# A change to a kernel

A Trainium2 kernel in raw Bass. Each change is traced through the code before it is run; then its result is given, and at the end why.

## The inputs

From the reference program:

~~~python
kernel_name = 'mk_adj_preln_d2_adj_r2_85e8ca'
~~~

The reference program's inputs, by name, type and shape:

~~~text
x: float32 [32, 256, 256]
adj: float32 [32, 256, 256]
L0_gnn_W: float32 [256, 512]
L1_gnn_W1: float32 [512, 256]
L1_gnn_b1: float32 [512]
L1_gnn_gamma: float32 [512]
L1_gnn_beta: float32 [512]
L1_gnn_W2: float32 [256, 512]
L1_gnn_b2: float32 [256]
~~~

## The kernel

This version passes the check below.

~~~python
from contextlib import ExitStack
import concourse.bass as bass
from concourse import mybir
ALU = mybir.AluOpType
ACT = mybir.ActivationFunctionType
F32 = mybir.dt.float32
F32R = mybir.dt.float32r
P = 128
EPS_LN = 1e-5
EPS_DEG = 1e-6
SPREAD_FROM = 3
TINY = 1.1754944e-38
class Graph:
    def __init__(self, round_, off, total):
        self.round, self.off, self.total = round_, off, total
        self.slot, self.slot4 = off % 2, off % 4
        self.exists = not isinstance(round_, int) or 0 <= off < total
    def plus(self, n):
        return Graph(self.round, self.off + n, self.total)
    def index(self):
        return self.round * 4 + self.off
    def count(self, per, part=None):
        return self.round * (4 * per) + (per * self.off + (per if part is None else part))
    def dma_count(self):
        return self.round * 32 + 16 * (self.off // 2 + 1)
    def x_count(self):
        return self.round * 16 + 16 * (self.off // 4 + 1)
    def spread_count(self):
        return self.round * 32 + 16 * ((self.off - 1) // 2)
def gnn_two_layers_kernel(nc, x, xT, adjT, WabT, W1T, b1, gamma, beta, W2T, b2, out):
    B, N, F = x.shape
    O2 = WabT.shape[1]
    HID = W1T.shape[1]
    NC, HC = N // P, HID // P
    assert N == F == 2 * P and O2 == 2 * F and HID == 4 * P and B % 2 == 0
    x_v = x.rearrange("b (c p) f -> b p c f", p=P)
    xT_v = xT.rearrange("b (c p) n -> b p c n", p=P)
    adjT_v = adjT.rearrange("b (c p) n -> b p c n", p=P)
    out_v = out.rearrange("b (c p) f -> b p c f", p=P)
    mean_rows = [nc.dram_tensor(f"mean_rows{i}", [N], F32, kind="Internal").ap() for i in range(2)]
    with ExitStack() as ctx:
        def sb(name, shape, dt=F32):
            return ctx.enter_context(nc.sbuf_tensor(name, shape, dt))
        def sem(name):
            return ctx.enter_context(nc.semaphore(name))
        ident = sb("ident", [P, P])
        ones = sb("ones", [P, P])
        per_hidden = sb("per_hidden", [P, P])
        neg_half, neg_one, eps_ln = (sb(n, [P, NC]) for n in ("neg_half", "neg_one", "eps_ln"))
        WabT_raw = sb("WabT_raw", [P, NC, O2])
        W1T_raw = sb("W1T_raw", [P, NC, HID])
        W2T_raw = sb("W2T_raw", [P, HC, F])
        gamma_s = sb("gamma_s", [P, HC])
        beta_s = sb("beta_s", [P, HC])
        W2g = sb("W2g", [P, HC, F])
        gamma_n, w2_mean = sb("gamma_n", [P, HC]), sb("w2_mean", [P, F])
        W2c = sb("W2c", [P, HC, F])
        Wab_hi, Wab_lo = sb("Wab_hi", [P, NC, O2], F32R), sb("Wab_lo", [P, NC, O2], F32R)
        W1_hi, W1_lo = sb("W1_hi", [P, NC, HID], F32R), sb("W1_lo", [P, NC, HID], F32R)
        W2_hi, W2_lo = sb("W2_hi", [P, HC, F], F32R), sb("W2_lo", [P, HC, F], F32R)
        b1_bc = sb("b1_bc", [P, HID])
        b2_bc = sb("b2_bc", [P, NC, F])
        cb_bc = sb("cb_bc", [P, F])
        x_s = [sb(f"x_s{i}", [P, NC, F]) for i in range(4)]
        adjT_s = [sb(f"adjT_s{i}", [P, NC, N]) for i in range(2)]
        adj_hi, adj_lo = sb("adj_hi", [P, NC, N], F32R), sb("adj_lo", [P, NC, N], F32R)
        stats1, mv1 = sb("stats1", [P, NC, 6]), [sb(f"mv1_{i}", [P, NC, 2]) for i in range(2)]
        mean_bc = [sb(f"mean_bc{i}", [P, N]) for i in range(2)]
        ve1 = sb("ve1", [P, NC])
        rstd1 = [sb(f"rstd1_{i}", [P, NC]) for i in range(2)]
        xT_s = [sb(f"xT_s{i}", [P, NC, N]) for i in range(2)]
        zT = sb("zT", [P, NC, N])
        hT_hi = [sb(f"hT_hi{i}", [P, NC, N], F32R) for i in range(2)]
        hT_lo = [sb(f"hT_lo{i}", [P, NC, N], F32R) for i in range(2)]
        V_hi, V_lo = sb("V_hi", [P, NC, F + 2], F32R), sb("V_lo", [P, NC, F], F32R)
        Q1 = sb("Q1", [P, NC, F])
        deg, rdeg = sb("deg", [P, NC]), sb("rdeg", [P, NC])
        agg = sb("agg", [P, NC, F])
        x1 = sb("x1", [P, NC, F])
        stats2, mv2 = sb("stats2", [P, NC, 6]), sb("mv2", [P, NC, 2])
        ve2, nm2, rstd2, nmr2 = (sb(n, [P, NC]) for n in ("ve2", "nm2", "rstd2", "nmr2"))
        h2 = sb("h2", [P, NC, F])
        h2_hi, h2_lo = sb("h2_hi", [P, NC, F], F32R), sb("h2_lo", [P, NC, F], F32R)
        HT = sb("HT", [P, NC, N], F32R)
        cnt, cnt1, Be, Be_lo = (sb(n, [P, NC]) for n in ("cnt", "cnt1", "Be", "Be_lo"))
        Be_hi = sb("Be_hi", [P, NC], F32R)
        B_hi, B_lo = sb("B_hi", [P, NC, N + 2], F32R), sb("B_lo", [P, NC, N + 2], F32R)
        A_hi = [sb(f"A_hi{i}", [P, NC, N], F32R) for i in range(4)]
        A_lo = [sb(f"A_lo{i}", [P, NC, N], F32R) for i in range(4)]
        D, Drec = sb("D", [P, NC]), sb("Drec", [P, NC])
        Dn = [sb(f"Dn{i}", [P, NC]) for i in range(2)]
        uT_hi, uT_lo = sb("uT_hi", [P, NC, N], F32R), sb("uT_lo", [P, NC, N], F32R)
        g = sb("g", [P, NC, HID])
        gsum, nmean3, var3 = (sb(n, [P, NC]) for n in ("gsum", "nmean3", "var3"))
        squares = sb("squares", [P, NC, HID])
        ve3, rstd3 = sb("ve3", [P, NC]), sb("rstd3", [P, NC])
        gT_hi, gT_lo = sb("gT_hi", [P, NC, HC, P], F32R), sb("gT_lo", [P, NC, HC, P], F32R)
        q = sb("q", [P, NC, F])
        q_hi, q_lo = sb("q_hi", [P, NC, F], F32R), sb("q_lo", [P, NC, F], F32R)
        y = [sb(f"y{i}", [P, NC, F]) for i in range(2)]
        bank = [ctx.enter_context(nc.psum_tensor(f"bank{i}", [P, 512], F32)) for i in range(8)]
        def chunks(t):
            return t[:, :].rearrange("p (c n) -> p c n", c=NC)
        ps_uT, ps_y = chunks(bank[0]), chunks(bank[5])
        ps_mean1 = [bank[i][:, 0:N] for i in (6, 0, 2)]
        ps_R = [bank[1], bank[2]]
        ps_A = [bank[4], bank[7]]
        ps_w1 = [bank[5], bank[6]]
        ps_gT = [bank[c][:, :].rearrange("p (o n) -> p o n", o=HC) for c in (0, 1)]
        ps_q = [bank[7], bank[6]]
        ps_mean, ps_cb = bank[6][:, 0:F], bank[4][:, 0:F]
        def ps_QV(g):
            return [bank[3], bank[5]] if isinstance(g.round, int) and g.off == 1 else [bank[2], bank[3]]
        w1_loaded, w2_loaded, rows_loaded = map(sem, ("w1_loaded", "w2_loaded", "rows_loaded"))
        wab_loaded = [sem(f"wab_loaded{i}") for i in range(NC)]
        x_loaded = [sem(f"x_loaded{i}") for i in range(4)]
        mean_stored = [sem(f"mean_stored{i}") for i in range(2)]
        mean_spread = [sem(f"mean_spread{i}") for i in range(2)]
        xT_loaded = [sem(f"xT_loaded{i}") for i in range(2)]
        adj_loaded = [sem(f"adj_loaded{i}") for i in range(2)]
        y_stored = [sem(f"y_stored{i}") for i in range(2)]
        names = ("const_zeroed const_ready "
                 "wab_hi_ready wab_ready w1_hi_ready w1_ready w2_scaled w2_sums_ready w2_centred cb_summed cb_ready w2_mean_ready w2g_ready w2_hi_ready w2_ready "
                 "mean1_ready QV_ready R_ready A_ready uT_ready w1out_ready gT_ready q_ready y_ready "
                 "adj_hi_ready QV_copied uT_hi_ready B_hi_ready g_ready hT_hi_ready gT_hi_ready A_hi_ready "
                 "h2_ready q_hi_ready "
                 "V_lo_ready stats1_ready mv1_ready uT_lo_ready HT_ready cnt1_ready Be_ready Be_hi_ready Be_lo_ready y_done conv1_ready "
                 "B_lo_ready nmean3_ready var3_ready deg_ready rdeg_ready agg_ready gT_lo_ready x1_ready "
                 "stats2_ready mv2_ready hT_lo_ready A_lo_ready Drec_ready Dn_ready h2_hi_ready qf_ready "
                 "adj_lo_ready w_lo_ready ve1_ready rstd1_ready zT_ready ve3_ready rstd3_ready ve2_ready rstd2_ready "
                 "norm2_ready x1b_ready h2_lo_ready q_lo_ready ypart_ready").split()
        s = {n: sem(n) for n in names}
        (const_zeroed, const_ready,
         wab_hi_ready, wab_ready, w1_hi_ready, w1_ready, w2_scaled, w2_sums_ready, w2_centred, cb_summed, cb_ready, w2_mean_ready, w2g_ready, w2_hi_ready, w2_ready,
         mean1_ready, QV_ready, R_ready, A_ready, uT_ready, w1out_ready, gT_ready, q_ready, y_ready,
         adj_hi_ready, QV_copied, uT_hi_ready, B_hi_ready, g_ready, hT_hi_ready, gT_hi_ready, A_hi_ready,
         h2_ready, q_hi_ready,
         V_lo_ready, stats1_ready, mv1_ready, uT_lo_ready, HT_ready, cnt1_ready, Be_ready, Be_hi_ready, Be_lo_ready, y_done, conv1_ready,
         B_lo_ready, nmean3_ready, var3_ready, deg_ready, rdeg_ready, agg_ready, gT_lo_ready, x1_ready,
         stats2_ready, mv2_ready, hT_lo_ready, A_lo_ready, Drec_ready, Dn_ready, h2_hi_ready, qf_ready,
         adj_lo_ready, w_lo_ready, ve1_ready, rstd1_ready, zT_ready, ve3_ready, rstd3_ready, ve2_ready, rstd2_ready,
         norm2_ready, x1b_ready, h2_lo_ready, q_lo_ready, ypart_ready) = (s[n] for n in names)
        LOOP_FROM, LOOP_ROUNDS = 1, (B - 5) // 4
        def run(eng, step, fill):
            for part in fill:
                part()
            with eng.Fori(0, LOOP_ROUNDS) as r:
                for j in range(4):
                    step(Graph(r, LOOP_FROM + j, B))
            for b in range(LOOP_FROM + 4 * LOOP_ROUNDS, B + 1):
                step(Graph(0, b, B))
        g0, g1, g2, g3, g4 = (Graph(0, k, B) for k in range(5))
        block = ctx.enter_context(nc.Block())
        @block.sync
        def _(sp):
            def load_x(g):
                if g.plus(-4).exists:
                    sp.wait_ge(x1_ready, g.plus(-4).count(1))
                sp.dma_start(x_s[g.slot4][:, :, :], x_v[g.index()]).then_inc(x_loaded[g.slot4], 16)
            def load_xT(g):
                if g.plus(-2).exists:
                    sp.wait_ge(zT_ready, g.plus(-2).count(1))
                sp.dma_start(xT_s[g.slot][:, :, :], xT_v[g.index()]).then_inc(xT_loaded[g.slot], 16)
            def load_adj(g):
                if g.plus(-2).exists:
                    sp.wait_ge(w_lo_ready, g.plus(-2).count(1))
                sp.dma_start(adjT_s[g.slot][:, :, :], adjT_v[g.index()]).then_inc(adj_loaded[g.slot], 16)
            def store_means(g):
                sp.wait_ge(mv1_ready, g.count(1))
                sp.dma_start(mean_rows[g.slot].rearrange("(c p) -> p c", p=P), mv1[g.slot][:, :, 0],
                             allow_slow_non_contiguous=True).then_inc(mean_stored[g.slot], 16)
            def spread_means(g):
                sp.wait_ge(mean_stored[g.slot], g.spread_count())
                sp.dma_start(mean_bc[g.slot][:, :],
                             mean_rows[g.slot].partition_broadcast(P)).then_inc(mean_spread[g.slot], 16)
            def store_y(g):
                sp.wait_ge(y_done, g.count(1))
                sp.dma_start(out_v[g.index()], y[g.slot][:, :, :]).then_inc(y_stored[g.slot], 16)
            def step(b):
                done, far, next_ = b.plus(-1), b.plus(3), b.plus(4)
                if next_.exists:
                    load_x(next_)
                if far.exists:
                    load_xT(far)
                    load_adj(far)
                    spread_means(far)
                if done.exists:
                    store_y(done)
                if next_.exists:
                    store_means(next_)
            def fill():
                load_x(g0)
                load_xT(g0)
                for k in range(NC):
                    sp.dma_start(WabT_raw[:, k, :], WabT[k * P:(k + 1) * P, :]).then_inc(wab_loaded[k], 16)
                load_adj(g0)
                load_x(g1)
                load_xT(g1)
                sp.dma_start(W2T_raw[:, :, :], W2T.rearrange("(c p) o -> p c o", p=P)).then_inc(w2_loaded, 16)
                sp.dma_start(gamma_s[:, :], gamma).then_inc(w2_loaded, 16)
                sp.dma_start(beta_s[:, :], beta).then_inc(w2_loaded, 16)
                load_x(g2)
                sp.dma_start(W1T_raw[:, :, :], W1T.rearrange("(c p) o -> p c o", p=P)).then_inc(w1_loaded, 16)
                load_adj(g1)
                load_x(g3)
                sp.dma_start(b1_bc[:, :], b1.partition_broadcast(P)).then_inc(rows_loaded, 16)
                for c in range(NC):
                    sp.dma_start(b2_bc[:, c, :], b2.partition_broadcast(P)).then_inc(rows_loaded, 16)
                load_xT(g2)
                load_adj(g2)
                store_means(g3)
            run(sp, step, [fill, lambda: step(g0)])
            for k in (B - 2, B - 1):
                sp.wait_ge(y_stored[k % 2], Graph(0, k, B).dma_count())
        @block.gpsimd
        def _(pool):
            def constants():
                pool.memset(ident[:, :], 0.0).then_inc(const_zeroed, 1)
                pool.memset(ones[:, :], 1.0)
                pool.memset(per_hidden[:, :], 1.0 / HID)
                pool.memset(neg_half[:, :], -0.5)
                pool.memset(neg_one[:, :], -1.0)
                pool.memset(eps_ln[:, :], EPS_LN)
                pool.memset(V_hi[:, :, F:F + 2].bitcast(F32), 1.0)
                pool.memset(B_hi[:, :, N:N + 2].bitcast(F32), 0.0)
                pool.memset(B_lo[:, :, N:N + 2].bitcast(F32), 0.0).then_inc(const_zeroed, 1)
                pool.wait_ge(const_zeroed, 2)
                pool.affine_select(out=ident[:, :], in_=ident[:, :], compare_op=ALU.not_equal, fill=1.0,
                                   base=0, pattern=[[-1, P]], channel_multiplier=1).then_inc(const_ready, 1)
                pool.wait_ge(const_ready, 1)
            def w1_low():
                pool.wait_ge(w1_hi_ready, 1)
                for k in range(NC):
                    for o in range(2):
                        cols = slice(o * F, (o + 1) * F)
                        i = pool.tensor_tensor(W1_lo[:, k, cols], W1T_raw[:, k, cols], W1_hi[:, k, cols].bitcast(F32),
                                               ALU.subtract)
                i.then_inc(w1_ready, 1)
            def gamma_mean():
                pool.wait_ge(w2_loaded, 48)
                pool.tensor_tensor(gamma_n[:, :], gamma_s[:, :], per_hidden[:, 0:HC], ALU.mult).then_inc(w2_scaled, 1)
            def wab_low():
                pool.wait_ge(wab_hi_ready, 1)
                pool.tensor_tensor(Wab_lo[:, 0, :], WabT_raw[:, 0, :], Wab_hi[:, 0, :].bitcast(F32),
                                   ALU.subtract).then_inc(wab_ready, 1)
            def w2_centre(o):
                pool.tensor_tensor(W2c[:, o, :], W2g[:, o, :], w2_mean[:, :], ALU.subtract).then_inc(w2_centred, 1)
            def w2_low():
                pool.wait_ge(w2_hi_ready, 1)
                for o in range(HC):
                    i = pool.tensor_tensor(W2_lo[:, o, :], W2c[:, o, :], W2_hi[:, o, :].bitcast(F32), ALU.subtract)
                i.then_inc(w2_ready, 1)
            def B_low_first():
                pool.wait_ge(Be_lo_ready, 1)
                pool.tensor_tensor(B_lo[:, :, 0:N], HT[:, :, :].bitcast(F32),
                                   Be_lo[:, :].unsqueeze(2).to_broadcast([P, NC, N]), ALU.mult).then_inc(B_lo_ready, 1)
            def q_low(g):
                for c in range(NC):
                    pool.wait_ge(q_hi_ready, g.count(NC, c + 1))
                    pool.tensor_tensor(q_lo[:, c, :], q[:, c, :], q_hi[:, c, :].bitcast(F32),
                                       ALU.subtract).then_inc(q_lo_ready, 1)
            def norm2(g):
                pool.wait_ge(mv2_ready, g.count(1))
                pool.tensor_tensor(ve2[:, :], mv2[:, :, 1], eps_ln[:, :], ALU.add)
                pool.tensor_tensor(nm2[:, :], mv2[:, :, 0], neg_one[:, :], ALU.mult).then_inc(ve2_ready, 1)
                pool.wait_ge(ve2_ready, g.count(1))
                pool.tensor_tensor(rstd2[:, :], ve2[:, :], neg_half[:, :], ALU.pow).then_inc(rstd2_ready, 1)
                pool.wait_ge(rstd2_ready, g.count(1))
                pool.tensor_tensor(nmr2[:, :], nm2[:, :], rstd2[:, :], ALU.mult).then_inc(norm2_ready, 1)
            def adj_low(g):
                pool.wait_ge(adj_hi_ready, g.count(1))
                pool.tensor_tensor(adj_lo[:, :, :], adjT_s[g.slot][:, :, :], adj_hi[:, :, :].bitcast(F32),
                                   ALU.subtract).then_inc(adj_lo_ready, 1)
            def centre_xT(g):
                pool.wait_ge(xT_loaded[g.slot], g.dma_count())
                pool.wait_ge(mean_spread[g.slot], g.spread_count())
                pool.wait_ge(hT_lo_ready, g.plus(-1).count(1))
                pool.tensor_tensor(zT[:, :, :], xT_s[g.slot][:, :, :],
                                   mean_bc[g.slot][:, :].unsqueeze(1).to_broadcast([P, NC, N]),
                                   ALU.subtract).then_inc(zT_ready, 1)
            def rstd_1(g):
                if g.plus(-1).exists:
                    pool.wait_ge(rstd1_ready, g.plus(-1).count(1))
                pool.wait_ge(mv1_ready, g.count(1))
                pool.tensor_tensor(ve1[:, :], mv1[g.slot][:, :, 1], eps_ln[:, :], ALU.add).then_inc(ve1_ready, 1)
                pool.wait_ge(ve1_ready, g.count(1))
                if g.plus(-2).exists:
                    pool.wait_ge(V_lo_ready, g.plus(-2).count(NC))
                pool.tensor_tensor(rstd1[g.slot][:, :], ve1[:, :], neg_half[:, :], ALU.pow).then_inc(rstd1_ready, 1)
            def rstd_3(g):
                pool.wait_ge(var3_ready, g.count(1))
                pool.tensor_tensor(ve3[:, :], var3[:, :], eps_ln[:, :], ALU.add).then_inc(ve3_ready, 1)
                pool.wait_ge(ve3_ready, g.count(1))
                pool.tensor_tensor(rstd3[:, :], ve3[:, :], neg_half[:, :], ALU.pow).then_inc(rstd3_ready, 1)
            def w_low(g):
                pool.wait_ge(B_hi_ready, g.count(1))
                pool.tensor_tensor(B_lo[:, :, N:N + 1], adjT_s[g.slot][:, :, 0:1],
                                   B_hi[:, :, N:N + 1].bitcast(F32), ALU.subtract).then_inc(w_lo_ready, 1)
            def y_part(g):
                pool.wait_ge(x1_ready, g.count(1))
                if g.plus(-2).exists:
                    pool.wait_ge(y_stored[g.slot], g.plus(-2).dma_count())
                pool.tensor_tensor(y[g.slot][:, :, :], x1[:, :, :], b2_bc[:, :, :],
                                   ALU.add).then_inc(x1b_ready, 1)
                pool.wait_ge(x1b_ready, g.count(1))
                pool.wait_ge(h2_ready, g.count(1))
                pool.tensor_tensor(y[g.slot][:, :, :], y[g.slot][:, :, :], h2[:, :, :],
                                   ALU.add).then_inc(ypart_ready, 1)
            def step(b):
                done, first, ahead, far = b.plus(-1), b.plus(1), b.plus(2), b.plus(3)
                if done.exists:
                    q_low(done)
                if first.exists:
                    norm2(first)
                if ahead.exists:
                    adj_low(ahead)
                if far.exists:
                    centre_xT(far)
                    rstd_1(far)
                if b.exists:
                    rstd_3(b)
                if ahead.exists:
                    w_low(ahead)
                if first.exists:
                    y_part(first)
            def fill():
                constants()
                rstd_1(g0)
                wab_low()
                adj_low(g0)
                rstd_1(g1)
                gamma_mean()
                B_low_first()
                w_low(g0)
                w1_low()
                rstd_1(g2)
                norm2(g0)
                adj_low(g1)
                pool.wait_ge(w2g_ready, 1)
                pool.wait_ge(w2_mean_ready, 1)
                pool.wait_ge(h2_lo_ready, 1)
                w2_centre(0)
                w2_centre(1)
                w_low(g1)
                w2_centre(2)
                w2_centre(3)
                pool.wait_ge(rows_loaded, 16 * (1 + NC))
                y_part(g0)
                w2_low()
            run(pool, step, [fill, lambda: step(g0)])
        @block.scalar
        def _(act):
            def wab_high(k):
                act.wait_ge(wab_loaded[k], 16)
                act.activation(Wab_hi[:, k, :], WabT_raw[:, k, :], ACT.Copy).then_inc(wab_hi_ready, 1)
            def w1_high():
                act.wait_ge(w1_loaded, 16)
                act.activation(W1_hi[:, :, :], W1T_raw[:, :, :], ACT.Copy).then_inc(w1_hi_ready, 1)
            def mean_copy():
                act.wait_ge(w2_sums_ready, 1)
                act.activation(w2_mean[:, :], ps_mean, ACT.Copy).then_inc(w2_mean_ready, 1)
            def w2_scale():
                for o in range(HC):
                    i = act.activation(W2g[:, o, :], W2T_raw[:, o, :], ACT.Copy, scale=gamma_s[:, o:o + 1])
                i.then_inc(w2g_ready, 1)
            def w2_high():
                act.wait_ge(w2_centred, HC)
                act.activation(W2_hi[:, :, :], W2c[:, :, :], ACT.Copy).then_inc(w2_hi_ready, 1)
            def cb_copy():
                act.wait_ge(cb_summed, 1)
                act.activation(cb_bc[:, :], ps_cb, ACT.Copy).then_inc(cb_ready, 1)
            def V_high(g, c):
                act.wait_ge(rstd1_ready, g.count(1))
                act.wait_ge(QV_ready, g.count(NC, c + 1))
                act.activation(V_hi[:, c, 0:F], ps_QV(g)[c][:, F:2 * F], ACT.Copy,
                               scale=rstd1[g.slot][:, c:c + 1])
            def Q_copy(g, c):
                if isinstance(g.round, int) and g.off == 1:
                    act.wait_ge(agg_ready, g0.count(1))
                act.activation(Q1[:, c, :], ps_QV(g)[c][:, 0:F], ACT.Copy,
                               scale=rstd1[g.slot][:, c:c + 1]).then_inc(QV_copied, 1)
            def A_high(g, c):
                act.wait_ge(A_ready, g.count(NC, c + 1))
                act.activation(A_hi[g.slot4][:, c, :], ps_A[c][:, 0:N], ACT.Copy).then_inc(A_hi_ready, 1)
            def gT_high(g, c):
                act.wait_ge(gT_ready, g.count(NC, c + 1))
                act.activation(gT_hi[:, c, :, :], ps_gT[c], ACT.Copy).then_inc(gT_hi_ready, 1)
            def uT_high(g):
                act.wait_ge(uT_ready, g.count(1))
                act.activation(uT_hi[:, :, :], ps_uT, ACT.Copy).then_inc(uT_hi_ready, 1)
            def q_high(g, c):
                act.wait_ge(qf_ready, g.count(NC, c + 1))
                act.activation(q_hi[:, c, :], q[:, c, :], ACT.Copy).then_inc(q_hi_ready, 1)
            def hT_high(g):
                act.wait_ge(zT_ready, g.count(1))
                act.activation(hT_hi[g.slot][:, :, :], zT[:, :, :], ACT.Relu).then_inc(hT_hi_ready, 1)
            def relu_g(g_, c):
                act.wait_ge(conv1_ready, g_.count(NC, c + 1))
                act.activation(g[:, c, :], g[:, c, :], ACT.Relu, accum_out=gsum[:, c:c + 1]).then_inc(g_ready, 1)
            def adj_high(g):
                act.wait_ge(adj_loaded[g.slot], g.dma_count())
                if g.plus(-1).exists:
                    act.wait_ge(R_ready, g.plus(-1).count(NC))
                act.activation(adj_hi[:, :, :], adjT_s[g.slot][:, :, :], ACT.Copy).then_inc(adj_hi_ready, 1)
            def mean_3(g):
                act.wait_ge(g_ready, g.count(NC))
                act.activation(nmean3[:, :], gsum[:, :], ACT.Copy,
                               scale=-(HID ** -1.5)).then_inc(nmean3_ready, 1)
            def h_2(g):
                act.wait_ge(norm2_ready, g.count(1))
                for c in range(NC):
                    i = act.activation(h2[:, c, :], x1[:, c, :], ACT.Relu, scale=rstd2[:, c:c + 1],
                                       bias=nmr2[:, c:c + 1])
                i.then_inc(h2_ready, 1)
            def h2_high(g):
                act.wait_ge(h2_ready, g.count(1))
                act.activation(h2_hi[:, :, :], h2[:, :, :], ACT.Copy).then_inc(h2_hi_ready, 1)
            def squares_3(g_):
                act.wait_ge(nmean3_ready, g_.count(1))
                for c in range(NC):
                    i = act.activation(squares[:, c, :], g[:, c, :], ACT.Square, scale=HID ** -0.5,
                                       bias=nmean3[:, c:c + 1], accum_out=var3[:, c:c + 1])
                i.then_inc(var3_ready, 1)
            def B_high(g):
                act.wait_ge(Be_ready, g.count(1))
                if g.plus(-1).exists:
                    act.wait_ge(A_ready, g.plus(-1).count(NC))
                act.activation(B_hi[:, :, N:N + 1], adjT_s[g.slot][:, :, 0:1], ACT.Copy)
                for c in range(NC):
                    i = act.activation(B_hi[:, c, 0:N], HT[:, c, :].bitcast(F32), ACT.Copy, scale=Be[:, c:c + 1])
                i.then_inc(B_hi_ready, 1)
            def step(b):
                done, first, ahead, far = b.plus(-1), b.plus(1), b.plus(2), b.plus(3)
                if b.exists:
                    uT_high(b)
                if done.exists:
                    for c in range(NC):
                        q_high(done, c)
                elif b.exists:
                    w2_high()
                if b.exists:
                    for c in range(NC):
                        relu_g(b, c)
                if ahead.exists:
                    adj_high(ahead)
                if first.exists:
                    A_high(first, 0)
                    A_high(first, 1)
                if ahead.exists:
                    V_high(ahead, 0)
                    Q_copy(ahead, 0)
                if b.exists:
                    mean_3(b)
                if first.exists:
                    h_2(first)
                if b.exists:
                    gT_high(b, 0)
                    gT_high(b, 1)
                if ahead.exists:
                    V_high(ahead, 1)
                    Q_copy(ahead, 1)
                if first.exists:
                    h2_high(first)
                if far.exists:
                    hT_high(far)
                if b.exists:
                    squares_3(b)
                if ahead.exists:
                    B_high(ahead)
            def fill():
                wab_high(0)
                wab_high(1)
                hT_high(g0)
                adj_high(g0)
                V_high(g0, 0)
                Q_copy(g0, 0)
                B_high(g0)
                V_high(g0, 1)
                Q_copy(g0, 1)
                hT_high(g1)
                w1_high()
                mean_copy()
                adj_high(g1)
                A_high(g0, 0)
                A_high(g0, 1)
                V_high(g1, 0)
                Q_copy(g1, 0)
                w2_scale()
                h_2(g0)
                h2_high(g0)
                V_high(g1, 1)
                Q_copy(g1, 1)
                cb_copy()
                B_high(g1)
                hT_high(g2)
            run(act, step, [fill, lambda: step(g0)])
        @block.vector
        def _(dve):
            def wab_low():
                dve.wait_ge(wab_hi_ready, 2)
                dve.tensor_tensor(Wab_lo[:, 1, :], WabT_raw[:, 1, :], Wab_hi[:, 1, :].bitcast(F32),
                                  ALU.subtract).then_inc(wab_ready, 1)
            def low_half(ready, count, out_, whole, hi, lo_ready):
                dve.wait_ge(ready, count)
                dve.tensor_tensor(out_, whole, hi.bitcast(F32), ALU.subtract).then_inc(lo_ready, 1)
            def V_low(g, c):
                dve.wait_ge(QV_copied, g.count(NC, c + 1))
                dve.scalar_tensor_tensor(out=V_lo[:, c, :], in0=ps_QV(g)[c][:, F:2 * F],
                                         scalar=rstd1[g.slot][:, c:c + 1], in1=V_hi[:, c, 0:F].bitcast(F32),
                                         op0=ALU.mult, op1=ALU.subtract).then_inc(V_lo_ready, 1)
            def final_q(g, c):
                dve.wait_ge(q_ready, g.count(NC, c + 1))
                dve.scalar_tensor_tensor(out=q[:, c, :], in0=ps_q[c][:, 0:F], scalar=rstd3[:, c:c + 1],
                                         in1=cb_bc[:, :], op0=ALU.mult, op1=ALU.add).then_inc(qf_ready, 1)
            def conv1(g_, c):
                dve.wait_ge(w1out_ready, g_.count(NC, c + 1))
                dve.scalar_tensor_tensor(out=g[:, c, :], in0=ps_w1[c][:, :], scalar=Dn[g_.slot][:, c:c + 1],
                                         in1=b1_bc[:, :], op0=ALU.mult, op1=ALU.add).then_inc(conv1_ready, 1)
            def A_low(g, c):
                dve.wait_ge(A_hi_ready, g.count(NC, c + 1))
                dve.tensor_scalar(D[:, c:c + 1], ps_A[c][:, N:N + 1], TINY, None, ALU.max)
                dve.tensor_tensor(A_lo[g.slot4][:, c, :], ps_A[c][:, 0:N],
                                  A_hi[g.slot4][:, c, :].bitcast(F32), ALU.subtract).then_inc(A_lo_ready, 1)
            def D_rec(g):
                dve.wait_ge(A_lo_ready, g.count(NC))
                dve.reciprocal(Drec[:, :], D[:, :]).then_inc(Drec_ready, 1)
            def D_n(g):
                dve.wait_ge(Drec_ready, g.count(1))
                dve.scalar_tensor_tensor(out=Dn[g.slot][:, :], in0=D[:, :], scalar=TINY, in1=Drec[:, :],
                                         op0=ALU.is_gt, op1=ALU.mult).then_inc(Dn_ready, 1)
            def hT_low(g):
                dve.wait_ge(hT_hi_ready, g.count(1))
                dve.scalar_tensor_tensor(out=hT_lo[g.slot][:, :, :], in0=zT[:, :, :], scalar=0.0,
                                         in1=hT_hi[g.slot][:, :, :].bitcast(F32), op0=ALU.max,
                                         op1=ALU.subtract).then_inc(hT_lo_ready, 1)
            def centre_xT(g):
                dve.wait_ge(xT_loaded[g.slot], g.dma_count())
                dve.wait_ge(mean1_ready, g.count(1))
                if g.plus(-1).exists:
                    dve.wait_ge(hT_lo_ready, g.plus(-1).count(1))
                dve.tensor_tensor(zT[:, :, :], xT_s[g.slot][:, :, :],
                                  ps_mean1[g.off].unsqueeze(1).to_broadcast([P, NC, N]),
                                  ALU.subtract).then_inc(zT_ready, 1)
            def stats_1(g):
                if g.plus(-2).exists:
                    dve.wait_ge(rstd1_ready, g.plus(-2).count(1))
                dve.wait_ge(x_loaded[g.slot4], g.x_count())
                for c in range(NC):
                    i = dve.bn_stats(stats1[:, c, :], x_s[g.slot4][:, c, :])
                i.then_inc(stats1_ready, 1)
                dve.wait_ge(stats1_ready, g.count(1))
            def aggr_1(g):
                for c in range(NC):
                    i = dve.bn_aggr(mv1[g.slot][:, c, :], stats1[:, c, :])
                i.then_inc(mv1_ready, 1)
            def degrees(g):
                for c in range(NC):
                    dve.wait_ge(R_ready, g.count(NC, c + 1))
                    i = dve.tensor_scalar(deg[:, c:c + 1], ps_R[c][:, F:F + 1], EPS_DEG, None, ALU.max)
                i.then_inc(deg_ready, 1)
            def deg_rec(g):
                dve.wait_ge(deg_ready, g.count(1))
                dve.reciprocal(rdeg[:, :], deg[:, :]).then_inc(rdeg_ready, 1)
            def aggregate(g):
                dve.wait_ge(rdeg_ready, g.count(1))
                for c in range(NC):
                    i = dve.scalar_tensor_tensor(out=agg[:, c, :], in0=ps_R[c][:, 0:F], scalar=rdeg[:, c:c + 1],
                                                 in1=Q1[:, c, :], op0=ALU.mult, op1=ALU.add)
                i.then_inc(agg_ready, 1)
            def residual(g):
                dve.wait_ge(agg_ready, g.count(1))
                if g.plus(-1).exists:
                    dve.wait_ge(x1b_ready, g.plus(-1).count(1))
                dve.scalar_tensor_tensor(out=x1[:, :, :], in0=agg[:, :, :], scalar=0.0,
                                         in1=x_s[g.slot4][:, :, :], op0=ALU.max,
                                         op1=ALU.add).then_inc(x1_ready, 1)
            def stats_2(g):
                dve.wait_ge(x1_ready, g.count(1))
                for c in range(NC):
                    i = dve.bn_stats(stats2[:, c, :], x1[:, c, :])
                i.then_inc(stats2_ready, 1)
            def aggr_2(g):
                for c in range(NC):
                    i = dve.bn_aggr(mv2[:, c, :], stats2[:, c, :])
                i.then_inc(mv2_ready, 1)
            def H_T(g):
                dve.wait_ge(adj_loaded[g.slot], g.dma_count())
                if g.plus(-1).exists:
                    dve.wait_ge(A_ready, g.plus(-1).count(NC))
                for c in range(NC):
                    i = dve.tensor_scalar(HT[:, c, :], adjT_s[g.slot][:, c, :], 0.0, None, ALU.not_equal,
                                          ALU.add, accum_out=cnt[:, c:c + 1])
                i.then_inc(HT_ready, 1)
            def count_1(g):
                dve.wait_ge(HT_ready, g.count(1))
                dve.tensor_scalar(cnt1[:, :], cnt[:, :], 1.0, None, ALU.max).then_inc(cnt1_ready, 1)
            def B_e(g):
                dve.wait_ge(cnt1_ready, g.count(1))
                dve.reciprocal(Be[:, :], cnt1[:, :]).then_inc(Be_ready, 1)
            def Be_high(g):
                dve.wait_ge(Be_ready, g.count(1))
                dve.tensor_copy(Be_hi[:, :], Be[:, :]).then_inc(Be_hi_ready, 1)
            def Be_low(g):
                low_half(Be_hi_ready, g.count(1), Be_lo[:, :], Be[:, :], Be_hi[:, :], Be_lo_ready)
            def B_low(g):
                dve.wait_ge(Be_lo_ready, g.count(1))
                for c in range(NC):
                    i = dve.tensor_scalar(B_lo[:, c, 0:N], HT[:, c, :].bitcast(F32), Be_lo[:, c:c + 1], None, ALU.mult)
                i.then_inc(B_lo_ready, 1)
            def gT_low(g, c):
                low_half(gT_hi_ready, g.count(NC, c + 1), gT_lo[:, c, :, :], ps_gT[c], gT_hi[:, c, :, :], gT_lo_ready)
            def uT_low(g):
                low_half(uT_hi_ready, g.count(1), uT_lo[:, :, :], ps_uT, uT_hi[:, :, :], uT_lo_ready)
            def h2_low(g):
                low_half(h2_hi_ready, g.count(1), h2_lo[:, :, :], h2[:, :, :], h2_hi[:, :, :], h2_lo_ready)
            def final_y(g):
                dve.wait_ge(y_ready, g.count(1))
                dve.wait_ge(ypart_ready, g.count(1))
                for c in range(NC):
                    i = dve.scalar_tensor_tensor(out=y[g.slot][:, c, :], in0=ps_y[:, c, :],
                                                 scalar=Dn[g.slot][:, c:c + 1], in1=y[g.slot][:, c, :],
                                                 op0=ALU.mult, op1=ALU.add)
                i.then_inc(y_done, 1)
            def step(b):
                done, first, ahead, far, next_ = b.plus(-1), b.plus(1), b.plus(2), b.plus(3), b.plus(4)
                if first.exists:
                    B_low(first)
                if b.exists:
                    uT_low(b)
                if first.exists:
                    degrees(first)
                if done.exists:
                    dve.wait_ge(rstd3_ready, done.count(1))
                    final_q(done, 0)
                if first.exists:
                    deg_rec(first)
                if done.exists:
                    final_q(done, 1)
                if first.exists:
                    aggregate(first)
                if b.exists:
                    dve.wait_ge(Dn_ready, b.count(1))
                    conv1(b, 0)
                if first.exists:
                    residual(first)
                if b.exists:
                    conv1(b, 1)
                if first.exists:
                    stats_2(first)
                if first.exists:
                    dve.wait_ge(stats2_ready, first.count(1))
                if ahead.exists:
                    H_T(ahead)
                if first.exists:
                    aggr_2(first)
                if first.exists:
                    A_low(first, 0)
                if ahead.exists:
                    count_1(ahead)
                if b.exists:
                    gT_low(b, 0)
                if first.exists:
                    A_low(first, 1)
                if done.exists:
                    final_y(done)
                if b.exists:
                    gT_low(b, 1)
                if ahead.exists:
                    B_e(ahead)
                if next_.exists:
                    stats_1(next_)
                if first.exists:
                    h2_low(first)
                if next_.exists:
                    aggr_1(next_)
                if first.exists:
                    D_rec(first)
                if ahead.exists:
                    Be_high(ahead)
                    V_low(ahead, 0)
                if first.exists:
                    D_n(first)
                if ahead.exists:
                    Be_low(ahead)
                    V_low(ahead, 1)
                if far.exists:
                    hT_low(far)
            def fill():
                stats_1(g0)
                aggr_1(g0)
                centre_xT(g0)
                wab_low()
                hT_low(g0)
                stats_1(g1)
                aggr_1(g1)
                H_T(g0)
                count_1(g0)
                B_e(g0)
                Be_high(g0)
                Be_low(g0)
                V_low(g0, 0)
                centre_xT(g1)
                V_low(g0, 1)
                stats_1(g2)
                hT_low(g1)
                aggr_1(g2)
                degrees(g0)
                deg_rec(g0)
                aggregate(g0)
                residual(g0)
                stats_2(g0)
                dve.wait_ge(stats2_ready, 1)
                aggr_2(g0)
                stats_1(g3)
                aggr_1(g3)
                A_low(g0, 0)
                A_low(g0, 1)
                H_T(g1)
                count_1(g1)
                D_rec(g0)
                B_e(g1)
                h2_low(g0)
                D_n(g0)
                Be_high(g1)
                V_low(g1, 0)
                Be_low(g1)
                V_low(g1, 1)
                centre_xT(g2)
                B_low(g1)
                uT_low(g0)
                degrees(g1)
                deg_rec(g1)
                dve.wait_ge(rows_loaded, 16 * (1 + NC))
                dve.wait_ge(Dn_ready, 1)
                conv1(g0, 0)
                aggregate(g1)
                conv1(g0, 1)
                hT_low(g2)
                residual(g1)
                stats_2(g1)
                H_T(g2)
                dve.wait_ge(stats2_ready, 2)
                aggr_2(g1)
                A_low(g1, 0)
                count_1(g2)
                gT_low(g0, 0)
                A_low(g1, 1)
                gT_low(g0, 1)
                B_e(g2)
                stats_1(g4)
                h2_low(g1)
                aggr_1(g4)
                D_rec(g1)
                Be_high(g2)
                V_low(g2, 0)
                D_n(g1)
                Be_low(g2)
                V_low(g2, 1)
                hT_low(g3)
            run(dve, step, [fill])
        @block.tensor
        def _(pe):
            def product(out_, pairs):
                for n, (lhsT, rhs) in enumerate(pairs):
                    i = pe.matmul(out_[:, 0:rhs.shape[-1]], lhsT, rhs, start=n == 0, stop=n == len(pairs) - 1)
                return i
            def three(lhs_hi, lhs_lo, rhs_hi, rhs_lo):
                return [pair for k in range(NC)
                        for pair in ((lhs_hi(k), rhs_hi(k)), (lhs_hi(k), rhs_lo(k)), (lhs_lo(k), rhs_hi(k)))]
            def part(c):
                return slice(c * P, (c + 1) * P)
            def w2_sums():
                pe.wait_ge(w2_scaled, 1)
                product(ps_mean, [(gamma_n[:, o:o + 1].to_broadcast([P, P]), W2T_raw[:, o, :])
                                  for o in range(HC)]).then_inc(w2_sums_ready, 1)
            def cb_sum():
                pe.wait_ge(A_lo_ready, g0.count(NC, 1))
                product(ps_cb, [(beta_s[:, o:o + 1].to_broadcast([P, P]), W2T_raw[:, o, :])
                                for o in range(HC)]).then_inc(cb_summed, 1)
            def warm_up(n):
                for _ in range(n):
                    pe.transpose(bank[7][:, 0:P], ones[:, :], ident[:, :])
            def mean_row(g):
                pe.wait_ge(mv1_ready, g.count(1))
                if g.off == 2:
                    pe.wait_ge(agg_ready, g0.count(1))
                for c in range(NC):
                    i = pe.transpose(ps_mean1[g.off][:, part(c)], mv1[g.slot][:, c, 0:1].to_broadcast([P, P]),
                                     ident[:, :])
                i.then_inc(mean1_ready, 1)
            def uT(g):
                pe.wait_ge(h2_lo_ready, g.count(1))
                pe.wait_ge(A_lo_ready, g.count(NC))
                for f in range(NC):
                    i = product(ps_uT[:, f, :], three(
                        lambda k: h2_hi[:, k, part(f)], lambda k: h2_lo[:, k, part(f)],
                        lambda k: A_hi[g.slot4][:, k, :], lambda k: A_lo[g.slot4][:, k, :]))
                i.then_inc(uT_ready, 1)
            def R(g):
                pe.wait_ge(V_lo_ready, g.count(NC))
                pe.wait_ge(adj_lo_ready, g.count(1))
                if isinstance(g.round, int) and g.off == 1:
                    pe.wait_ge(zT_ready, g2.count(1))
                for c in range(NC):
                    product(ps_R[c], three(
                        lambda k: adj_hi[:, k, part(c)], lambda k: adj_lo[:, k, part(c)],
                        lambda k: V_hi[:, k, :], lambda k: V_lo[:, k, :])).then_inc(R_ready, 1)
            def A(g, c):
                if c == 0:
                    pe.wait_ge(B_lo_ready, g.count(1))
                    pe.wait_ge(w_lo_ready, g.count(1))
                    if isinstance(g.round, int) and g.off == 1:
                        pe.wait_ge(cb_ready, 1)
                product(ps_A[c], [
                    pair for e in range(NC) for pair in (
                        (HT[:, e, part(c)], B_hi[:, e, :]), (HT[:, e, part(c)], B_lo[:, e, :]))]
                        ).then_inc(A_ready, 1)
            def hidden(g):
                pe.wait_ge(uT_lo_ready, g.count(1))
                if not g.plus(-1).exists:
                    pe.wait_ge(w1_ready, 1)
                for c in range(NC):
                    if g.plus(-1).exists and c == 1:
                        pe.wait_ge(qf_ready, g.plus(-1).count(NC))
                    elif c == 1:
                        pe.wait_ge(w2_mean_ready, 1)
                    product(ps_w1[c], three(
                        lambda f: uT_hi[:, f, part(c)], lambda f: uT_lo[:, f, part(c)],
                        lambda f: W1_hi[:, f, :], lambda f: W1_lo[:, f, :])).then_inc(w1out_ready, 1)
            def y_out(g):
                pe.wait_ge(q_lo_ready, g.count(NC))
                if g.plus(1).exists:
                    pe.wait_ge(conv1_ready, g.plus(1).count(NC, 1))
                for c in range(NC):
                    i = product(ps_y[:, c, :], three(
                        lambda k: A_hi[g.slot4][:, k, part(c)], lambda k: A_lo[g.slot4][:, k, part(c)],
                        lambda k: q_hi[:, k, :], lambda k: q_lo[:, k, :]))
                i.then_inc(y_ready, 1)
            def g_transposed(g_):
                for c in range(NC):
                    pe.wait_ge(g_ready, g_.count(NC, c + 1))
                    if g_.plus(1).exists and c == 1:
                        pe.wait_ge(agg_ready, g_.plus(1).count(1))
                    for o in range(HC):
                        i = pe.transpose(ps_gT[c][:, o, :], g[:, c, part(o)], ident[:, :])
                    i.then_inc(gT_ready, 1)
            def QV(g):
                pe.wait_ge(hT_lo_ready, g.count(1))
                if g.plus(-1).exists and not (isinstance(g.round, int) and g.off == 1):
                    pe.wait_ge(agg_ready, g.plus(-1).count(1))
                for c in range(NC):
                    product(ps_QV(g)[c], three(
                        lambda f: hT_hi[g.slot][:, f, part(c)], lambda f: hT_lo[g.slot][:, f, part(c)],
                        lambda f: Wab_hi[:, f, :], lambda f: Wab_lo[:, f, :])).then_inc(QV_ready, 1)
            def q_raw(g):
                if not g.plus(-1).exists:
                    pe.wait_ge(w2_ready, 1)
                if g.plus(1).exists:
                    pe.wait_ge(A_lo_ready, g.plus(1).count(NC))
                for c in range(NC):
                    pe.wait_ge(gT_lo_ready, g.count(NC, c + 1))
                    product(ps_q[c], [
                        pair for o in range(HC) for pair in (
                            (gT_hi[:, c, o, :], W2_hi[:, o, :]), (gT_hi[:, c, o, :], W2_lo[:, o, :]),
                            (gT_lo[:, c, o, :], W2_hi[:, o, :]))]).then_inc(q_ready, 1)
            def step(b):
                done, first, ahead = b.plus(-1), b.plus(1), b.plus(2)
                if b.exists:
                    uT(b)
                if first.exists:
                    R(first)
                    A(first, 0)
                if b.exists:
                    hidden(b)
                if first.exists:
                    A(first, 1)
                if ahead.exists:
                    QV(ahead)
                if b.exists:
                    g_transposed(b)
                if done.exists:
                    y_out(done)
                if b.exists:
                    q_raw(b)
            def fill():
                pe.wait_ge(const_ready, 1)
                warm_up(28)
                mean_row(g0)
                warm_up(14)
                pe.wait_ge(wab_ready, 2)
                QV(g0)
                mean_row(g1)
                w2_sums()
                R(g0)
                A(g0, 0)
                A(g0, 1)
                QV(g1)
                mean_row(g2)
                cb_sum()
            run(pe, step, [fill, lambda: step(g0)])
def kernel(x, adj, L0_gnn_W, L1_gnn_W1, L1_gnn_b1, L1_gnn_gamma, L1_gnn_beta, L1_gnn_W2, L1_gnn_b2):
    import numpy as np
    import concourse.bacc as bacc
    from concourse.bass_utils import run_bass_kernel_spmd
    x = np.ascontiguousarray(x)
    F = x.shape[2]
    W = np.asarray(L0_gnn_W)
    arrays = {
        "x": x,
        "xT": np.ascontiguousarray(np.transpose(x, (0, 2, 1))),
        "adjT": np.ascontiguousarray(np.transpose(np.asarray(adj), (0, 2, 1))),
        "WabT": np.ascontiguousarray(W.reshape(W.shape[0], 2, F).transpose(2, 1, 0).reshape(F, -1)),
        "W1T": np.ascontiguousarray(np.asarray(L1_gnn_W1).T),
        "b1": np.ascontiguousarray(L1_gnn_b1),
        "gamma": np.ascontiguousarray(np.asarray(L1_gnn_gamma).reshape(-1, P).T),
        "beta": np.ascontiguousarray(np.asarray(L1_gnn_beta).reshape(-1, P).T),
        "W2T": np.ascontiguousarray(np.asarray(L1_gnn_W2).T),
        "b2": np.ascontiguousarray(L1_gnn_b2),
    }
    nc = bacc.Bacc("TRN2", target_bir_lowering=False, num_devices=1)
    args = [nc.dram_tensor(n, a.shape, mybir.dt.from_np(a.dtype), kind="ExternalInput").ap()
            for n, a in arrays.items()]
    args.append(nc.dram_tensor("out", x.shape, F32, kind="ExternalOutput").ap())
    gnn_two_layers_kernel(nc, *args)
    r = run_bass_kernel_spmd(nc, [arrays], core_ids=[0])
    return r.results[0]["out"]
~~~

## The check

Each version is built for the chip and then run in the instruction-level simulator with its race detector on. The run must end, and the outputs must be finite and agree with the reference within bounds. A version can fail by a data race, a semaphore race, a deadlock, NaN or inf, wrong values, a read of memory that it has not written, or a refusal by the build. The simulator fills memory that was never written with NaN and refuses most reads of bytes that still belong to an earlier tile.

## Change 1, to the kernel above

~~~diff
--- before.py
+++ after.py
@@ -88,7 +88,7 @@
         A_hi = [sb(f"A_hi{i}", [P, NC, N], F32R) for i in range(4)]
         A_lo = [sb(f"A_lo{i}", [P, NC, N], F32R) for i in range(4)]
         D, Drec = sb("D", [P, NC]), sb("Drec", [P, NC])
-        Dn = [sb(f"Dn{i}", [P, NC]) for i in range(2)]
+        Dn = [sb(f"Dn{i}", [P, NC]) for i in range(4)]
         uT_hi, uT_lo = sb("uT_hi", [P, NC, N], F32R), sb("uT_lo", [P, NC, N], F32R)
         g = sb("g", [P, NC, HID])
         gsum, nmean3, var3 = (sb(n, [P, NC]) for n in ("gsum", "nmean3", "var3"))
@@ -451,11 +451,11 @@
                     Q_copy(ahead, 0)
                 if b.exists:
                     mean_3(b)
-                if first.exists:
-                    h_2(first)
                 if b.exists:
                     gT_high(b, 0)
                     gT_high(b, 1)
+                if first.exists:
+                    h_2(first)
                 if ahead.exists:
                     V_high(ahead, 1)
                     Q_copy(ahead, 1)
@@ -514,7 +514,7 @@
                                          in1=cb_bc[:, :], op0=ALU.mult, op1=ALU.add).then_inc(qf_ready, 1)
             def conv1(g_, c):
                 dve.wait_ge(w1out_ready, g_.count(NC, c + 1))
-                dve.scalar_tensor_tensor(out=g[:, c, :], in0=ps_w1[c][:, :], scalar=Dn[g_.slot][:, c:c + 1],
+                dve.scalar_tensor_tensor(out=g[:, c, :], in0=ps_w1[c][:, :], scalar=Dn[g_.slot4][:, c:c + 1],
                                          in1=b1_bc[:, :], op0=ALU.mult, op1=ALU.add).then_inc(conv1_ready, 1)
             def A_low(g, c):
                 dve.wait_ge(A_hi_ready, g.count(NC, c + 1))
@@ -526,7 +526,7 @@
                 dve.reciprocal(Drec[:, :], D[:, :]).then_inc(Drec_ready, 1)
             def D_n(g):
                 dve.wait_ge(Drec_ready, g.count(1))
-                dve.scalar_tensor_tensor(out=Dn[g.slot][:, :], in0=D[:, :], scalar=TINY, in1=Drec[:, :],
+                dve.scalar_tensor_tensor(out=Dn[g.slot4][:, :], in0=D[:, :], scalar=TINY, in1=Drec[:, :],
                                          op0=ALU.is_gt, op1=ALU.mult).then_inc(Dn_ready, 1)
             def hT_low(g):
                 dve.wait_ge(hT_hi_ready, g.count(1))
@@ -618,7 +618,7 @@
                 dve.wait_ge(ypart_ready, g.count(1))
                 for c in range(NC):
                     i = dve.scalar_tensor_tensor(out=y[g.slot][:, c, :], in0=ps_y[:, c, :],
-                                                 scalar=Dn[g.slot][:, c:c + 1], in1=y[g.slot][:, c, :],
+                                                 scalar=Dn[g.slot4][:, c:c + 1], in1=y[g.slot][:, c, :],
                                                  op0=ALU.mult, op1=ALU.add)
                 i.then_inc(y_done, 1)
             def step(b):
@@ -655,34 +655,30 @@
                     aggr_2(first)
                 if first.exists:
                     A_low(first, 0)
+                    A_low(first, 1)
                 if ahead.exists:
                     count_1(ahead)
+                    B_e(ahead)
+                if ahead.exists:
+                    V_low(ahead, 0)
                 if b.exists:
                     gT_low(b, 0)
-                if first.exists:
-                    A_low(first, 1)
+                    gT_low(b, 1)
+                if next_.exists:
+                    stats_1(next_)
+                if first.exists:
+                    D_rec(first)
+                if next_.exists:
+                    aggr_1(next_)
+                if ahead.exists:
+                    Be_high(ahead)
+                    V_low(ahead, 1)
+                    Be_low(ahead)
                 if done.exists:
                     final_y(done)
-                if b.exists:
-                    gT_low(b, 1)
-                if ahead.exists:
-                    B_e(ahead)
-                if next_.exists:
-                    stats_1(next_)
                 if first.exists:
                     h2_low(first)
-                if next_.exists:
-                    aggr_1(next_)
-                if first.exists:
-                    D_rec(first)
-                if ahead.exists:
-                    Be_high(ahead)
-                    V_low(ahead, 0)
-                if first.exists:
                     D_n(first)
-                if ahead.exists:
-                    Be_low(ahead)
-                    V_low(ahead, 1)
                 if far.exists:
                     hT_low(far)
             def fill():
~~~

### Trace

1. Hunks, in order.
 - `Dn` grows from two `[P, NC]` buffers to four.
 - ACT `step`: `h_2(first)` moves behind `gT_high(b, 0/1)` (x1, h2, banks 0 and 1).
 - `conv1`, `D_n` and `final_y` index `Dn` by `slot4`.
 - DVE `step`: `A_low(first, 1)`, `B_e`, `V_low(ahead, 0)`, both `gT_low`, `stats_1`, `D_rec`, `aggr_1` and `V_low(ahead, 1)` move earlier. `final_y(done)` moves later, and `D_n(first)` follows `h2_low(first)`. DVE `fill` is unchanged.

2. Space and naming. The growth is 2 × 8 bytes of data per partition, and the large tensors sum to about 152 KiB against roughly 208 usable. `D_n` is the only writer of `Dn` and both readers use the same index. In the loop `off` is 1..4 and the graph is 4r+off, so graph 5 (r=1, off=1) uses slot 1. As `first` one step earlier it was r=0, off=5, also slot 1. At r=1, b=5, `done` has off 0, slot 0, and graph 4 was written under slot 0. The names agree.

3. Is Dn written before use? `D_n(first)` increments `Dn_ready`, and `conv1(b)` sits behind `dve.wait_ge(Dn_ready, b.count(1))`. For b=1 that is 2, supplied by `D_n(g1)` in fill. `final_y(done)` reads one step later still. Old slot contents belong to graph first-4, already consumed.

4. D and Drec. Both `A_low` calls write D, and `D_rec` waits `A_lo_ready` at NC per graph. `D_n` waits `Drec_ready`. The next writer of D is `A_low` in the following step, behind `D_n` on the DVE and behind that step's `dve.wait_ge(Dn_ready, b.count(1))`, which `D_n` meets. Nothing between them touches D.

5. Does the early `B_e(ahead)` overwrite Be while ACT `B_high(first)` reads it? `H_T(ahead)` waits `A_ready` for first. PE `A` waits `w_lo_ready`, and Pool `w_low` waits `B_hi_ready`, so that read has ended. cnt1 is covered by `cnt1_ready`. `Be_low(ahead)` waits `Be_hi_ready`, and it overwrites Be_lo after `B_low(first)` has read it at the top of the step.

6. `V_low(ahead, 0)` now precedes `gT_low`. It waits `QV_copied` at 2·ahead+1, after ACT has read bank 2. V_lo was read by `R(first)`, and QV(ahead) waits `agg_ready` of first, which follows `R_ready`. Could this wait cycle? PE reaches QV(ahead) after `hidden(b)` and `A(first, 1)`. They need `uT_lo_ready`, `qf_ready`, `B_lo_ready` and `w_lo_ready`, all produced before this point. V_low(ahead, 1) additionally needs ACT past `gT_high(b)` and `h_2(first)`.

7. ACT order at b=0. `gT_high(g0, 0)` waits for `g_transposed(g0)`, which needs conv1, relu_g and `agg_ready` of g1. None needs `h_2(g1)`. `h_2(g1)` needs `norm2_ready` 2, supplied through `mv2_ready` from `aggr_2(g1)`, which precedes `gT_low(g0, 0)` in the DVE fill. A middle trip b=5 has the same chain with `norm2(6)`, so no cycle appears.

8. Later h_2: can residual overwrite x1, or norm2 overwrite nmr2, before h_2 has read them? `h2_low(first)` waits `h2_hi_ready`, and ACT h2_high follows `h2_ready`. `h2_low` ends the DVE step before the next residual and aggr_2, so both overwrites come later. h2_hi and h2_lo were read by uT(b), finished by `uT_high(b)` and `uT_low(b)`.

9. Later final_y: y_part(first) shares y's slot with done and waits `y_stored` for it. Does final_y(done) need anything behind y_part(first) on Pool? Its predecessors need `norm2(first)`, `q_low(done)` and `rstd_1(ahead)`, all earlier on Pool. SP's load_x(next) precedes store_y(done), so `stats_1(next)` gets its data; `store_means(next)` follows and nothing before it needs it.

10. Bank 5. hidden(b+1) writes it after `uT_lo_ready` of b+1, which the DVE issues after final_y(b-1). The last y_out(B-1) waits `q_lo_ready` from `final_q(B-1)` in step B, behind final_y(B-2) in step B-1. Both reads precede the rewrites.

11. Other banks. Bank 7: q_raw(b) waits `A_lo_ready` of first at NC. Banks 0 and 1: gT_low waits `gT_hi_ready`, and PE q_raw waits `gT_lo_ready` before the next uT and R. Bank 3: R(ahead) waits both `V_lo_ready` increments, ahead of the next QV. gT_hi and gT_lo of the previous graph were read by q_raw(done), closed by `q_ready` through `final_q(done)`.

12. mv1. aggr_1(next) reuses the buffer of ahead, which Pool and a DMA read. stats_1 waits `rstd1_ready` of ahead. For the DMA, hT_low(ahead) in the prior step follows zT(ahead), which waits `mean_spread`, itself behind `mean_stored`. stats1 is safe because `stats_1` ends with its own wait; `D_rec` in between touches neither.

13. Every moved read keeps its ordering and no wait depends on later work. The riskiest new position is final_y(done) near the end of the step, sharing bank 5 and y. `pe.wait_ge(uT_lo_ready, g.count(1))` and the y_stored wait close it. The forecast is a pass, the residual risk being an overlooked cycle among five queues.

Verdict before the run: it passes the check (chance of passing: 94 in 100).

### Result

The version passed the check. It also gave the right result on a Trainium2 chip.

## Why change 1 passed

A near version failed with a data race:

~~~text
RaceCondition: Single-core race (core 0)
READ(Dn0) without proper synchronization with prior op WRITE(Dn0) which is DVE instruction #131, but this READ is only synchronized with DVE instructions through #127.
Prior Instruction I-1678 : DVE TensorScalarPtr wait:S[Drec_ready]>=R[DVE_tmp_1571] out=[dt.float32@Dn0_set:[[2, 128], [1, 2]]] in=[dt.float32@D_set:[[2, 128], [1, 2]], 0.000000000000000000000000000000000000011754944, dt.float32@Drec_set:[[2, 128], [1, 2]]] op0=AluOpType.is_gt reverse0=False op1=AluOpType.mult reverse1=False apply_transpose=False is_tensor_scalar_addr=False is_scalar_tensor_tensor=True is_tensor_tensor_scan=False negate_second_output=False  update:S[Dn_ready]++1
[cut]
~~~

From that version to this one (the hunks that bear on the fault; one other is left out):

~~~diff
--- before.py
+++ after.py
@@ -89,5 +89,5 @@
         A_lo = [sb(f"A_lo{i}", [P, NC, N], F32R) for i in range(4)]
         D, Drec = sb("D", [P, NC]), sb("Drec", [P, NC])
-        Dn = [sb(f"Dn{i}", [P, NC]) for i in range(2)]
+        Dn = [sb(f"Dn{i}", [P, NC]) for i in range(4)]
         uT_hi, uT_lo = sb("uT_hi", [P, NC, N], F32R), sb("uT_lo", [P, NC, N], F32R)
         g = sb("g", [P, NC, HID])
@@ -515,5 +515,5 @@
             def conv1(g_, c):
                 dve.wait_ge(w1out_ready, g_.count(NC, c + 1))
-                dve.scalar_tensor_tensor(out=g[:, c, :], in0=ps_w1[c][:, :], scalar=Dn[g_.slot][:, c:c + 1],
+                dve.scalar_tensor_tensor(out=g[:, c, :], in0=ps_w1[c][:, :], scalar=Dn[g_.slot4][:, c:c + 1],
                                          in1=b1_bc[:, :], op0=ALU.mult, op1=ALU.add).then_inc(conv1_ready, 1)
             def A_low(g, c):
@@ -527,5 +527,5 @@
             def D_n(g):
                 dve.wait_ge(Drec_ready, g.count(1))
-                dve.scalar_tensor_tensor(out=Dn[g.slot][:, :], in0=D[:, :], scalar=TINY, in1=Drec[:, :],
+                dve.scalar_tensor_tensor(out=Dn[g.slot4][:, :], in0=D[:, :], scalar=TINY, in1=Drec[:, :],
                                          op0=ALU.is_gt, op1=ALU.mult).then_inc(Dn_ready, 1)
             def hT_low(g):
@@ -619,5 +619,5 @@
                 for c in range(NC):
                     i = dve.scalar_tensor_tensor(out=y[g.slot][:, c, :], in0=ps_y[:, c, :],
-                                                 scalar=Dn[g.slot][:, c:c + 1], in1=y[g.slot][:, c, :],
+                                                 scalar=Dn[g.slot4][:, c:c + 1], in1=y[g.slot][:, c, :],
                                                  op0=ALU.mult, op1=ALU.add)
                 i.then_inc(y_done, 1)
@@ -660,24 +660,24 @@
                     count_1(ahead)
                     B_e(ahead)
+                if ahead.exists:
+                    V_low(ahead, 0)
+                if b.exists:
+                    gT_low(b, 0)
+                    gT_low(b, 1)
                 if next_.exists:
                     stats_1(next_)
-                if ahead.exists:
-                    V_low(ahead, 0)
+                if first.exists:
+                    D_rec(first)
                 if next_.exists:
                     aggr_1(next_)
-                if b.exists:
-                    gT_low(b, 0)
-                    gT_low(b, 1)
-                if first.exists:
-                    D_rec(first)
                 if ahead.exists:
                     Be_high(ahead)
                     V_low(ahead, 1)
                     Be_low(ahead)
+                if done.exists:
+                    final_y(done)
                 if first.exists:
                     h2_low(first)
                     D_n(first)
-                if done.exists:
-                    final_y(done)
                 if far.exists:
                     hT_low(far)
~~~

The easiest place to break is `Dn`. `final_y(done)` reads it for graph b-1, and `D_n(first)` writes it for graph b+1. With two buffers, `off % 2` gives both graphs the same one.

The near version kept two buffers and issued `D_n(first)` before `final_y(done)`. Its message names `WRITE(Dn0)` by I-1678, the `is_gt`/`mult` instruction of `D_n`, as DVE #131. The reader was synchronized only through #127. The reader is not named; it is likely `final_y(done)`, since `conv1` stands behind a `Dn_ready` wait. That read would also have taken another graph's value.

The version that passed differs from the near version in two points about `Dn`. `range(4)` with `Dn[g.slot4]` puts b-1 and b+1 in different buffers. `final_y(done)` also stands before `D_n(first)` again, as in the kernel before the change. The first alone likely suffices. The kernel before the change has only the second, with `D_rec(first)` behind `final_y(done)` so that `D_n`'s `Drec_ready` wait covers that read, and passes the check; in the new step order neither was run alone.

The value `final_y(done)` reads was covered one step earlier by `dve.wait_ge(Dn_ready, b.count(1))`, since that step's b is now `done`. The deciding rule is a same-engine read-after-write without a wait. The message shows it, and the Trainium skill's VectorE page says the DRAIN does not make it safe.

The trace in hindsight. Steps 2 and 3 decided it: one slot name for writer and readers, the `Dn_ready` wait, and old contents that "belong to graph first-4, already consumed". Step 3 never says that two buffers would put `done` and `first` together, and step 13 ranks bank 5 and y as riskiest, although the near fault lay in `Dn`.

Step 1 is false where it lists both `gT_low` among the calls that move earlier: `gT_low(b, 0)` now stands behind `A_low(first, 1)`, `B_e(ahead)` and `V_low(ahead, 0)`, which used to follow it. Only `gT_low(b, 1)` moved ahead of `final_y(done)`. Step 6 does treat the new order of `V_low(ahead, 0)` and `gT_low` correctly.

Step 8 is false where it says "`h2_low` ends the DVE step": `D_n(first)` and `hT_low(far)` follow it. Its conclusion stands, because both still precede the next `residual` and `aggr_2`.

The recounted figures hold: about 152 KiB of tensors, `Dn_ready` 2 for b=1, and slots 1 and 0 in step 2. The run settles the doubt of step 13 about a cycle among five queues. No step rested on left-out lines.

To carry over. When a consumer and a later graph's producer on one Vector queue are reordered, take the distance between their graphs modulo the buffer count. If they share a buffer, the old read must stay before the new write, and the new write needs a wait or an explicit drain that covers that read; otherwise that read needs a buffer the new write does not touch. Either way the read needs a wait or an explicit drain that covers its own writer.
